# A change to a kernel

A Trainium2 kernel in raw Bass. Each change is traced through the code before it is run; then its result is given, and at the end why.

## The inputs

From the reference program:

~~~python
kernel_name = 'mk_gnn_resnorm_d4_gnn_r32_3bca52'
~~~

The reference program's inputs, by name, type and shape:

~~~text
x: float32 [3125, 128]
src: int32 [100000]
dst: int32 [100000]
edge_attr_16: float32 [100000, 16]
edge_attr_32: float32 [100000, 32]
edge_type_9: int32 [100000]
L0_gnn_Wl1: float32 [128, 128]
L0_gnn_bl1: float32 [128]
L0_gnn_Wr1: float32 [128, 128]
L0_gnn_Wl2: float32 [128, 128]
L0_gnn_bl2: float32 [128]
L0_gnn_Wr2: float32 [128, 128]
L1_gnn_W_msg: float32 [128, 128]
L1_gnn_b_msg: float32 [128]
L1_gnn_edge_embed: float32 [9, 128]
L1_gnn_W_ih: float32 [384, 128]
L1_gnn_W_hh: float32 [384, 128]
L1_gnn_b_ih: float32 [384]
L1_gnn_b_hh: float32 [384]
L2_gnn_vn_emb: float32 [1, 128]
L2_gnn_conv_edge_w: float32 [3, 16, 128]
L2_gnn_conv_edge_b: float32 [3, 128]
L2_gnn_conv_w1: float32 [3, 128, 256]
L2_gnn_conv_b1: float32 [3, 256]
L2_gnn_conv_w2: float32 [3, 256, 128]
L2_gnn_conv_b2: float32 [3, 128]
L2_gnn_bn_gamma: float32 [3, 128]
L2_gnn_bn_beta: float32 [3, 128]
L2_gnn_vn_w1: float32 [2, 128, 256]
L2_gnn_vn_b1: float32 [2, 256]
L2_gnn_vn_g1: float32 [2, 256]
L2_gnn_vn_be1: float32 [2, 256]
L2_gnn_vn_w2: float32 [2, 256, 128]
L2_gnn_vn_b2: float32 [2, 128]
L2_gnn_vn_g2: float32 [2, 128]
L2_gnn_vn_be2: float32 [2, 128]
L3_gnn_Wl0: float32 [128, 128]
L3_gnn_bl0: float32 [128]
L3_gnn_Wr0: float32 [128, 128]
L3_gnn_br0: float32 [128]
L3_gnn_We0: float32 [32, 128]
L3_gnn_att0: float32 [4, 32]
L3_gnn_b0: float32 [128]
L3_gnn_g0: float32 [128]
L3_gnn_be0: float32 [128]
L3_gnn_Wl1: float32 [128, 128]
L3_gnn_bl1: float32 [128]
L3_gnn_Wr1: float32 [128, 128]
L3_gnn_br1: float32 [128]
L3_gnn_We1: float32 [32, 128]
L3_gnn_att1: float32 [4, 32]
L3_gnn_b1: float32 [128]
L3_gnn_g1: float32 [128]
L3_gnn_be1: float32 [128]
L3_gnn_Wl2: float32 [128, 128]
L3_gnn_bl2: float32 [128]
L3_gnn_Wr2: float32 [128, 128]
L3_gnn_br2: float32 [128]
L3_gnn_We2: float32 [32, 128]
L3_gnn_att2: float32 [1, 128]
L3_gnn_b2: float32 [128]
L3_gnn_g2: float32 [128]
L3_gnn_be2: float32 [128]
~~~

## The kernel

This version passes the check below. Parts that the changes do not touch are left out, as marked.

~~~python
import concourse.bass as bass
from concourse import mybir
from contextlib import ExitStack
F32, I32 = mybir.dt.float32, mybir.dt.int32
ALU, ACT, AX = mybir.AluOpType, mybir.ActivationFunctionType, mybir.AxisListType
P = 128
D = 128
N, E = 3125, 100000
TILES = -(-N // P)
NP = TILES * P
CH = 4
GE = CH * P
GROUPS = -(-E // GE)
CHUNKS = GROUPS * CH
EP = GROUPS * GE
STEPS = GROUPS + TILES - 1
RING = 8
PEEL = 12
NSG = STEPS + 4
NSP = STEPS + 12
BF16, F16 = mybir.dt.bfloat16, mybir.dt.float16
TYPES = 9
# ... lines 23 to 28 left out
AHEAD = 7
# ... lines 30 to 35 left out
BANKS = len(BLOCKS)
# ... lines 37 to 42 left out
def stages():
# ... lines 44 to 78 left out
    for l in range(3):
        yield from pieces(("pe", f"gat {l} transpose"), ("act", f"gat {l} transposed"), ("pe", f"gat {l} left"),
                          ("dve", f"gat {l} left out"), ("pe", f"gat {l} right"), ("dve", f"gat {l} right out"),
                          ("act", f"gat {l} right part 0"), ("dve", f"gat {l} right rest 1"),
                          ("act", f"gat {l} right part 1"), ("dve", f"gat {l} right rest 2"),
                          ("act", f"gat {l} right part 2"))
        yield from whole(("dve", f"gat {l} edges"))
        yield from norm(f"gat {l}")
    yield from pieces(("dve", "gat 2 affine"), ("act", "gat 2 relu"))
# ... lines 88 to 92 left out
def build(nc, a, out):
    ctx = ExitStack()
    with ctx:
        def sb(name, shape, dt=F32):
            return ctx.enter_context(nc.sbuf_tensor(name, shape, dt))
        def sem(name):
            return ctx.enter_context(nc.semaphore(name))
# ... lines 100 to 102 left out
        hr = sb("hr", [P, NP])
# ... lines 104 to 110 left out
        halves = sb("halves", [P, TILES, 6])
        st = sb("st", [P, TILES, 2])
        root, rstd = sb("root", [P, TILES]), sb("rstd", [P, TILES])
        eps = sb("eps", [P, 1])
# ... lines 115 to 121 stand in the diff
        pcol = sb("pcol", [P, 3])
        ones = sb("ones", [P, P])
        selcnt = sb("selcnt", [TYPES + 1, 1])
        ends, endi, past_g = hr[:, 2000:2000 + GROUPS], hr[0:TILES - 1, 2200:2200 + GROUPS].bitcast(I32), \
            hr[:, 2400:2400 + GROUPS]
        past, gstep = hr[:, 2600:2600 + NSP], hr[:, 2900:2900 + NSP]
        gl = sb("gl", [P, 1])
        past_b, tstep_b = hr[:, 1100:1100 + STEPS_B], hr[:, 1300:1300 + STEPS_B]
# ... lines 130 to 153 left out
        rows_i = hr[0:CROWS, 0:RW].bitcast(I32)
        rows_f = w2[0:CROWS, 0:RW]
        pen = w2[0:CROWS, RW:2 * RW]
        arena = sb("rows_and_onehots", [P, 2 * RING * CH * D])
# ... lines 158 to 164 stand in the diff
        OHB8 = [xr[:, i * CB * P // 2:(i + 1) * CB * P // 2].bitcast(BF16) for i in range(2)]
        far8 = xr[:, CB * P:2 * CB * P]
        counts = [arena[:, i * COUNTED:(i + 1) * COUNTED] for i in range(2)]
        by_target = [w1[:, :], w2[:, :]]
        by_source = [arena[:, 0:NP], arena[:, NP:2 * NP], hr[:, :]]
        ADJ = [w1[:, :], w2[:, :], arena[:, 0:NP], arena[:, NP:2 * NP]]
        ea1 = [sb(f"ea1{i}", [65, P]) for i in range(4)]
        pn = [sb(f"pn{i}", [16, P]) for i in range(RING)]
        ea4 = [hr[:, i * P:(i + 1) * P] for i in range(RING)]
        WT = [hr[:, RING * P + i * CH * 132:RING * P + (i + 1) * CH * 132] for i in range(2)]
        spare = [w[:, k * 512:(k + 1) * 512] for w in (w1, w2) for k in range(6)]
# ... lines 176 to 182 stand in the diff
        segrhs = sb("segrhs", [P, CH * 5])
        segout = [sb(f"segout{i}", [P, CH * 5]) for i in range(2)]
        sval = sb("sval", [P, 16])
        smx = sb("smx", [P, 4])
# ... lines 187 to 189 left out
        delta = sb("delta", [P, 16])
        fall = sb("fall", [P, 16])
# ... lines 192 to 199 left out
        W = {}
# ... lines 201 to 207 left out
            n = a[k].shape[1]
            W[k] = sb("r_" + k, [P, n])
            loads.append((W[k][:, :], a[k].to_broadcast([P, n])))
# ... lines 211 to 220 stand in the diff
        loaded = sem("loaded")
        lists_in = sem("lists_in")
        stored = sem("stored")
        dlink = sem("dlink")
        alink = sem("alink")
        plink = sem("plink")
        fcopy = sem("fcopy")
        n_loads, n_lists = len(loads) + 1, 6
        gathered = [sem(f"gathered{q}") for q in range(RING)]
        edge_rows_in = [sem(f"edge_rows{q}") for q in range(RING)]
        pairs_begun = sem("pairs_begun")
        lists_made, groups_landed = sem("lists_made"), sem("groups_landed")
        source_onehot, source_used = sem("source_onehot"), sem("source_used")
        local_targets, far_targets, target_onehot = sem("local_targets"), sem("far_targets"), sem("target_onehot")
        bank_counted, bank_added, counts_out = sem("bank_counted"), sem("bank_added"), sem("counts_out")
# ... lines 236 to 241 stand in the diff
        before = dict(rows=0, listed=0, gathered=[0] * RING)
        def sems(name, *kinds, rows=0):
            d = {k: sem(f"{name}_{k}") for k in ("onehot", "scattered", "added", *kinds)}
            d["gathered"], d["gathered before"] = gathered, list(before["gathered"])
            used = [-(-(GROUPS - q) // RING) for q in range(RING)]
            d["landed"], d["passes before"] = groups_landed, len(EDGES)
            before["gathered"] = [b + 16 * CH * k for b, k in zip(before["gathered"], used)]
            d["listed"], d["listed before"] = lists_made, before["listed"]
            before["listed"] += GROUPS // 2 + 1
            if rows:
                d["edge_data"], d["rows"], d["rows before"] = edge_rows_in, rows, before["rows"]
                before["rows"] += 16 * rows * NSG // RING
            EDGES.append(name)
            return d
# ... lines 256 to 265 stand in the diff
        def begin(eng, name):
            if TURNS[name]:
                eng.wait_ge(turn, TURNS[name])
            if PIECES[name]:
                for p in range(len(COLS)):
                    eng.wait_ge(piece[p], PIECES[name])
# ... lines 272 to 279 left out
        PASS_TABLES = (*[f"gin {l} edges" for l in range(3)],
                       *[f"gat {l} edges" for l in range(3)])
        IN_TABLE = {name: STORES + 16 * len(COLS) * (k + 1) for k, name in enumerate(PASS_TABLES)}
        block = ctx.enter_context(nc.Block())
        def held(eng, semaphore, value):
            if not (isinstance(value, int) and value < 1):
                eng.wait_ge(semaphore, value)
        def on(s):
            return not isinstance(s, int) or s >= 0
        def walk(eng, body, ahead=0, rounds=1, each_turn=None):
            for s in range(-ahead, PEEL):
                body(s, s % RING)
            span = rounds * RING
            with eng.Fori(0, (STEPS - PEEL) // span) as j:
                if each_turn:
                    each_turn()
                for k in range(PEEL, PEEL + span):
                    body(j * span + k, k % RING)
        def rows_landed(s, u, S):
            n = S["rows"]
            return (s - u) * (16 * n // RING) + (16 * n + S["rows before"])
        def by_twos(eng, body):
            for s in range(2):
                body(s, s)
            with eng.Fori(1, STEPS_B // 2) as j:
                for u in range(2):
                    body(j * 2 + u, u)
# ... lines 307 to 309 left out
        def _(sp):
# ... lines 311 to 319 left out
            def store(made, x, dst):
                for p, (c, w) in enumerate(COLS):
                    sp.wait_ge(piece[p], PIECES[made] + 1)
# ... lines 323 to 336 stand in the diff
                    for u in range(RING):
                        load(j * RING + u, u)
            sp.wait_ge(turn, TURNS["step order"] + 1)
# ... lines 340 to 342 left out
            begin(sp, "adjacency")
            sp.sem_inc(counts_out, 1)
            for t in range(TILES):
# ... lines 346 to 351 left out
                sp.dma_start(adjacency[t * P:(t + 1) * P, :], arena[:, bass.ds(at, NP)]).then_inc(counts_out, 16)
                sp.dma_start(type_counts[:, t * (TYPES + 1):(t + 1) * (TYPES + 1)],
                             arena[:, bass.ds(at + NP, TYPES + 1)]).then_inc(counts_out, 16)
            begin(sp, "sage 1 edges")
            sp.wait_ge(counts_out, FLUSH * TILES + 1)
            for t in range(TILES + 1):
                if t < TILES:
                    held(sp, blocks_turned, BANKS * (t - 1))
# ... lines 360 to 364 left out
            for k, name in enumerate(SUMS):
                begin(sp, name)
                for t in range(TILES):
                    i = k * TILES + t
                    held(sp, summed_up, TILES + i - len(ADJ) + 1 if i >= len(ADJ) else 0)
# ... lines 370 to 386 stand in the diff
                    sp.dma_start(out[c:c + w].rearrange("(t p) f -> p t f", p=P),
                                 res[:, c:c + w].rearrange("p (t f) -> p t f", f=D)).then_inc(stored, 16)
                else:
                    assert w == P
                    sp.dma_start(out[c:N], res[0:N - c, c:c + w]).then_inc(stored, 16)
            sp.wait_ge(stored, IN_TABLE["gat 2 edges"] + 16 * len(COLS))
        @block.gpsimd
        def _(pool):
# ... lines 395 to 400 left out
            for m in (ident, ones, selcnt):
# ... lines 402 to 411 left out
            link(pool.affine_select(out=ident[:, :], in_=ident[:, :], compare_op=ALU.not_equal, fill=1.0, base=0,
# ... lines 413 to 422 left out
            def order_fields(s):
                g = pool.value_load(group_i[0:1, bass.ds(s, 1)], min_val=0, max_val=GROUPS - 1)
                pool.tensor_copy(fields[:, bass.ds(s * 16, 16)], packed[:, bass.ds(g * 16, 16)]).then_inc(fcopy, 1)
# ... lines 426 to 429 left out
            for S, name in zip(ALL, EDGES):
                pool.wait_ge(stored, IN_TABLE[name])
                def list_rows(k, slot, S=S):
                    pool.tensor_copy(idx8[slot][:, :], src_g[:, bass.ds(k * 2 * CH, 2 * CH)]).then_inc(S["listed"], 1)
# ... lines 434 to 440 left out
                def announce(k, slot, S=S):
# ... lines 442 to 445 left out
                    pool.sem_inc(S["landed"], 2)
                def fetch_groups(k, slot, S=S, list_rows=list_rows, fetch_rows=fetch_rows, announce=announce):
                    if not (isinstance(k, int) and k < RING // 2):
                        done = pool.value_load(taken_i[0:1, bass.ds(k * 2 + (1 - RING), 1)], min_val=1, max_val=STEPS)
                        pool.wait_ge(S["weighted"] if "weighted" in S else S["summed"], done)
                        pool.sem_inc(pairs_begun, 1)
# ... lines 452 to 468 left out
        def _(act):
# ... lines 470 to 476 left out
            def root_of(name):
                for p, _, ts in pieces(name):
                    act.activation(root[:, ts.start:ts.stop], st[:, ts.start:ts.stop, 1], ACT.Sqrt,
                                   bias=eps[:, 0:1]).then_inc(piece[p], 1)
            def out_of_psum(name, dst, func=ACT.Copy, **more):
                for p, cs, _ in pieces(name):
                    if func == ACT.Copy:
                        act.copy(dst[:, cs], ps[:, cs]).then_inc(piece[p], 1)
                    else:
                        act.activation(dst[:, cs], ps[:, cs], func, **more).then_inc(piece[p], 1)
            def order_fields(s):
                g = act.value_load(group_i[0:1, bass.ds(s, 1)], min_val=0, max_val=GROUPS - 1)
                act.copy(fields[:, bass.ds(s * 16, 16)], packed[:, bass.ds(g * 16, 16)]).then_inc(fcopy, 1)
# ... lines 490 to 494 left out
            def target_onehots(s, u):
                act.wait_ge(local_targets, s + 1)
                held(act, target_onehot, s)
                for c in range(CB):
                    act.activation(far8[:, c * P:(c + 1) * P], iota_d[:, :], ACT.Abs, scale=-1.0,
                                   bias=local_dst[u][:, c:c + 1]).then_inc(far_targets, 1)
                act.wait_ge(far_targets, s * CB + CB)
                held(act, bank_counted, s * PARTS - PARTS)
                act.activation(OHB8[u], far8, ACT.Relu, scale=-1.0, bias=1.0).then_inc(target_onehot, 1)
            by_twos(act, target_onehots)
            out_of_psum("x transposed", ht)
            begin(act, "type counts out")
            for c, w in COLS:
                m = act.copy(cnt[:, c:c + w], ps[0:TYPES + 1, c:c + w])
            m.then_inc(turn, 1)
            begin(act, "sage 1 edges")
            for t in range(TILES):
# ... lines 512 to 514 left out
                for b in range(BANKS):
                    act.wait_ge(blocks_turned, BANKS * t + b + 1)
                    act.copy(by_source[t % 3][:, columns_of(b)], ps[:, columns_of(b)]).then_inc(blocks_copied, 1)
            for l in (1, 2):
                if l == 1:
                    act.wait_ge(turned_stored, 16 * TILES)
                for p, cs, _ in pieces(f"sage {l} relu"):
                    act.activation(hr[:, cs], w1[:, cs], ACT.Relu).then_inc(piece[p], 1)
# ... lines 523 to 526 left out
            out_of_psum("gru r gate", w1, ACT.Sigmoid, bias=gbias[:, 0:1])
            for p, cs, _ in pieces("gru n"):
                act.activation(w1[:, cs], w1[:, cs], ACT.Tanh, bias=W["col_L1_gnn_b_ih"][:, 2:3]).then_inc(piece[p], 1)
            out_of_psum("gru z gate", w2, ACT.Sigmoid, bias=gbias[:, 1:2])
            root_of("gru norm root")
            out_of_psum("gru transposed", ht, ACT.Identity, bias=vn[:, 0:1])
            for l in range(3):
                out_of_psum(f"gin {l} rows out", hr)
                S = GIN[l]
                begin(act, f"gin {l} edges")
# ... lines 537 to 544 stand in the diff
                        v = act.activation(vm[:, k:k + 1], ps[:, 512 * k:512 * k + 1], ACT.Relu,
                                           scale=vs1[:, 2 * l + k:2 * l + k + 1], bias=vb1[:, 2 * l + k:2 * l + k + 1])
                    v.then_inc(turn, 1)
                    stage(f"gin {l} virtual down out")
                    act.activation(vt[:, :], ps[:, 0:1], ACT.Relu, scale=vs2[:, l:l + 1],
                                   bias=vb2[:, l:l + 1]).then_inc(turn, 1)
                for k in range(2):
                    out_of_psum(f"gin {l} up {k} out", w2 if k == 0 else hr, ACT.Relu,
                                bias=W["col_L2_gnn_conv_b1"][:, 2 * l + k:2 * l + k + 1])
                out_of_psum(f"gin {l} down out", w1, ACT.Relu if l < 2 else ACT.Identity,
                            scale=bnv[:, 2 * l:2 * l + 1], bias=bnv[:, 2 * l + 1:2 * l + 2])
            root_of("gin norm root")
            for l in range(3):
                H = HEADS[l]
                C = D // H
                S = GAT[l]
                if l == 0:
                    out_of_psum("gat 0 transposed", ht)
                else:
                    out_of_psum(f"gat {l} transposed", ht, ACT.Relu, scale=W[f"col_L3_gnn_g{l - 1}"][:, 0:1],
                                bias=W[f"col_L3_gnn_be{l - 1}"][:, 0:1])
                for k in range(3):
                    for p, cs, ts in pieces(f"gat {l} right part {k}"):
                        act.copy(right_parts[:, k, ts.start:ts.stop],
                                 w1[:, cs].rearrange("p (t f) -> p t f", f=D)).then_inc(piece[p], 1)
                begin(act, f"gat {l} edges")
                act.wait_ge(stored, IN_TABLE[f"gat {l} edges"])
                def body(s, u, S=S, H=H, C=C, KH=CH * H):
                    if on(s):
                        act.wait_ge(S["max_drop"], s + 1)
                        act.activation(scl[u % 2][:, 0:H], mdif[u % 2][:, 0:H], ACT.Exp).then_inc(S["scale"], 1)
                        act.wait_ge(S["delta"], s + 1)
                        act.activation(fall[:, 0:KH], delta[:, 0:KH], ACT.Relu, scale=-1.0).then_inc(S["fall"], 1)
# ... lines 578 to 588 stand in the diff
                    held(act, S["onehot"], s + AHEAD)
                    for c in range(CH):
# ... lines 591 to 597 stand in the diff
                walk(act, body, AHEAD, rounds=13)
                root_of(f"gat {l} norm root")
            for p, cs, _ in pieces("gat 2 relu"):
                act.activation(w1[:, cs], w1[:, cs], ACT.Relu).then_inc(piece[p], 1)
            root_of("last norm root")
        @block.tensor
        def _(pe):
            def stage(name):
                assert ENGINE[name] == "pe"
                begin(pe, name)
# ... lines 608 to 610 left out
            def transpose_all(name, x):
                for p, _, ts in pieces(name):
                    for t in ts:
                        m = pe.transpose(ps[:, t * P:(t + 1) * P], x[:, t * P:(t + 1) * P], ident[:, :])
# ... lines 615 to 625 left out
            def scatter(s, u, S):
                if not (isinstance(s, int) and s < 2):
# ... lines 628 to 635 left out
            pe.matmul(bank(0, NSP), ones[0:TILES - 1, :], past[0:TILES - 1, :], start=True, stop=True).then_inc(turn, 1)
            begin(pe, "adjacency")
            def count_edges(s, u):
                pe.wait_ge(target_onehot, s + 1)
                for pair in range(0, CB, 2):
                    pe.wait_ge(source_onehot, s * CB + (pair + 2))
                    for b in range(PARTS):
                        if pair == 0 and not (isinstance(s, int) and s < 1):
                            pe.wait_ge(bank_added, s * PARTS + (b + 1 - PARTS))
                        for c in (pair, pair + 1):
                            to = ps[:, columns_of(b)] if b < BANKS else bank(BANKS, TYPES + 1)
                            of = SOH[c][:, columns_of(b)] if b < BANKS else TOHB[u][:, c, :]
# ... lines 648 to 676 left out
            for t in range(TILES):
# ... lines 678 to 681 left out
                sum_tile(bank(BANKS, P), res, by_source[t % 3])
            def sum_rows(name, x):
                begin(pe, name)
                for t in range(TILES):
# ... lines 686 to 688 left out
                    sum_tile(bank(i % 4, P), x, ADJ[i % len(ADJ)])
            for l in (1, 2):
                if l == 2:
                    sum_rows("sage 2 edges", hr)
                rows_of(f"sage {l} neighbours", agg, W[f"L0_gnn_Wl{l}"][:, :])
                rows_of(f"sage {l} self", ht, W[f"L0_gnn_Wr{l}"][:, :])
                transpose_all(f"sage {l} transpose", hr if l == 1 else res)
            sum_rows("gru edges", res)
# ... lines 697 to 702 left out
            transpose_all("gru state rows", hr)
            transpose_all("gru transpose", res)
            for l in range(3):
                transpose_all(f"gin {l} rows", ht)
                S = GIN[l]
                begin(pe, f"gin {l} edges")
                def project(s, u, S=S, l=l):
                    pe.wait_ge(S["edge_data"][u], rows_landed(s, u, S))
                    if not (isinstance(s, int) and s < 2):
                        pe.wait_ge(S["summed"], s - 1)
# ... lines 713 to 723 stand in the diff
                    for k in range(2):
                        m = pe.matmul(ps[:, 512 * k:512 * k + 1], W["L2_gnn_vn_w1"][:, (2 * l + k) * D:(2 * l + k + 1) * D],
                                      vsum[:, :], start=True, stop=True)
                    m.then_inc(turn, 1)
                    stage(f"gin {l} virtual down")
# ... lines 729 to 734 left out
                for k in range(2):
                    features_of(f"gin {l} up {k}", (up[k], w1))
                features_of(f"gin {l} down", (down[0], w2), (down[1], hr))
            transpose_all("gin transpose", w1)
            for l in range(3):
                H = HEADS[l]
                C = D // H
                KH = CH * H
                S = GAT[l]
                transpose_all(f"gat {l} transpose", res if l == 0 else w1)
                rows_of(f"gat {l} left", ht, W[f"L3_gnn_Wl{l}"][:, :])
                rows_of(f"gat {l} right", ht, W[f"L3_gnn_Wr{l}"][:, :])
                begin(pe, f"gat {l} edges")
                term = [bank(1), bank(2)]
                score_t, scan_back, seg_max = bank(3, P, KH), bank(4, KH + CH), bank(5, CH * (H + 1))
                max_of_edge, sums = bank(6, KH), bank(7, H * (C + 1))
                def project(s, u, S=S, l=l):
                    t = pe.value_load(tile_i[0:1, bass.ds(s, 1)], min_val=0, max_val=TILES - 1)
                    right = [xrb[:, bass.ds(t * (3 * D) + k * D, D)] for k in range(3)]
# ... lines 754 to 763 stand in the diff
                    if on(s):
                        pe.wait_ge(S["new_max"], s + 1)
                        for c in range(CH):
                            m = pe.matmul(max_of_edge[:, c * H:(c + 1) * H], OHT[u][:, c * P:(c + 1) * P],
                                          mnew[:, 0:H], start=True, stop=True)
                        m.then_inc(S["max_of_edge"], 1)
                    if on(s + 2):
# ... lines 771 to 786 stand in the diff
                            m = pe.matmul(seg_max[:, c * (H + 1):(c + 1) * (H + 1)],
                                          OH[(u + 2) % RING][:, c * P:(c + 1) * P],
                                          segrhs[:, c * (H + 1):(c + 1) * (H + 1)], start=True, stop=True)
                        m.then_inc(S["seg_max"], 1)
                    if on(s + 3):
                        pe.wait_ge(S["score"], s + 4)
                        pe.transpose(score_t, score[(u + 3) % 4][:, 0:KH], ident[:, :]).then_inc(S["score_t"], 1)
                    if on(s):
                        pe.wait_ge(S["weighted"], s + 1)
                        held(pe, S["added"], s)
                        for c in range(CH):
                            m = pe.matmul(sums, OH[u][:, c * P:(c + 1) * P],
                                          WT[u % 2][:, c * H * (C + 1):(c + 1) * H * (C + 1)],
                                          start=(c == 0), stop=(c == CH - 1))
                        m.then_inc(S["scattered"], 1)
                walk(pe, body, AHEAD, rounds=13)
        @block.vector
        def _(dve):
# ... lines 805 to 810 left out
            def stage(name):
                assert ENGINE[name] == "dve"
                begin(dve, name)
# ... lines 814 to 835 left out
            def one_hot(s, u, S):
                dve.tensor_tensor(OH[u][:, :].rearrange("p (c d) -> p c d", d=P),
                                  dloc[:, bass.ds(s * CH, CH)][:, :, None].to_broadcast([P, CH, P]),
                                  targets[:, None, :].to_broadcast([P, CH, P]), ALU.is_equal).then_inc(S["onehot"], 1)
            def finish(S):
                dve.wait_ge(S["landed"], GROUPS * (1 + S["passes before"]))
                for q in range(RING):
                    if "rows" in S:
                        dve.wait_ge(S["edge_data"][q], rows_landed(NSG - RING + q, q, S))
                dve.wait_ge(S["added"], STEPS)
                dve.sem_inc(turn, 1)
# ... lines 847 to 896 left out
            def order_fields(s):
                g = dve.value_load(group_i[0:1, bass.ds(s, 1)], min_val=0, max_val=GROUPS - 1)
                dve.tensor_copy(fields[:, bass.ds(s * 16, 16)], packed[:, bass.ds(g * 16, 16)]).then_inc(fcopy, 1)
# ... lines 900 to 922 left out
                                       V["bn_beta"][:, l:l + 1], ALU.add))
            for scale, bias, g, b, be in ((vs1, vb1, "vn_g1", "vn_b1", "vn_be1"), (vs2, vb2, "vn_g2", "vn_b2", "vn_be2")):
                link(dve.tensor_scalar(scale[:, :], V[g][:, :], INV, None, ALU.mult))
# ... lines 926 to 932 stand in the diff
            link(dve.memset(counts[1], 0.0))
            def add_counts(s, u):
                if not (isinstance(s, int) and s < 1):
                    done = dve.value_load(tile_b[0:1, bass.ds(s - 1, 1)], min_val=0, max_val=TILES - 1)
                    dve.wait_ge(counts_out, done * FLUSH + 1)
                for b in range(PARTS):
                    cs = columns_of(b) if b < BANKS else slice(NP, COUNTED)
                    counted = ps[:, cs] if b < BANKS else bank(BANKS, TYPES + 1)
                    dve.wait_ge(bank_counted, s * PARTS + (b + 1))
                    dve.scalar_tensor_tensor(out=counts[u][:, cs], in0=counts[1 - u][:, cs], scalar=keep[:, bass.ds(s, 1)],
                                             in1=counted, op0=ALU.mult, op1=ALU.add).then_inc(bank_added, 1)
            def source_onehots(s, u):
                g = dve.value_load(group_b[0:1, bass.ds(s, 1)], min_val=0, max_val=GROUPS_B - 1)
                lists = packed[:, bass.ds(g * (4 * CB), 4 * CB)].rearrange("p (h f c) -> p h f c", h=2, f=4)
                held(dve, target_onehot, s - 1)
                dve.tensor_scalar(local_dst[u][:, :].rearrange("p (h c) -> p h c", h=2), lists[:, :, 1],
                                  first_node[:, bass.ds(s, 1)], None, ALU.subtract).then_inc(local_targets, 1)
                held(dve, bank_counted, s * PARTS - PARTS)
# ... lines 951 to 954 left out
                for c in range(CB):
                    if c == CB - 2 and not (isinstance(s, int) and s < 1):
                        add_counts(s - 1, 1 - u)
                    if c % 2 == 0 and c < CB - 2:
                        held(dve, source_used, s * 3 + (c // 2 - 2))
                    dve.tensor_scalar(SOH[c], node_ids, packed[:, bass.ds(g * (4 * CB) + (c // CH * 16 + c % CH), 1)], None,
# ... lines 961 to 964 left out
            dve.sem_inc(turn, 1)
            def sums_of(name):
                stage(name)
                first = 0 if name not in SUMS else TILES * (1 + SUMS.index(name))
                for t in range(TILES):
                    dve.wait_ge(summed_up, first + t + 1)
                    summed = bank((first + t - TILES) % 4, P) if first else bank(BANKS, P)
                    dve.tensor_copy(agg[:, t * P:(t + 1) * P], summed).then_inc(sums_out, 1)
                dve.wait_ge(sums_out, first + TILES)
                dve.sem_inc(turn, 1)
            def add_sums(s, u, S):
# ... lines 976 to 980 left out
                dve.tensor_tensor(w, w, bank(u % 2, P), ALU.add).then_inc(S["added"], 1)
# ... lines 982 to 1005 left out
            for p, cs, _ in pieces("gru state"):
                link(dve.tensor_tensor(hr[:, cs], ht[:, cs], w1[:, cs], ALU.subtract))
                link(dve.tensor_tensor(hr[:, cs], hr[:, cs], w2[:, cs], ALU.mult))
                dve.tensor_tensor(hr[:, cs], hr[:, cs], w1[:, cs], ALU.add).then_inc(piece[p], 1)
# ... lines 1010 to 1013 left out
            for l in range(3):
                S = GIN[l]
                stage(f"gin {l} edges")
# ... lines 1017 to 1021 left out
                def add_term(s, u, S=S):
                    need = dve.value_load(need_i[0:1, bass.ds(s, 1)], min_val=1, max_val=GROUPS)
                    at = dve.value_load(slot_i[0:1, bass.ds(s, 1)], min_val=0, max_val=(RING - 1) * CH * D)
                    dve.wait_ge(S["landed"], need + S["passes before"] * GROUPS)
                    dve.wait_ge(S["projected"], s + 1)
                    dve.tensor_tensor(rows[u], Gall[:, bass.ds(at, CH * D)], bank(2 + u % 2),
                                      ALU.add).then_inc(S["summed"], 1)
                one_hot(0, 0, S)
                add_term(0, 0)
                def body(s, u, S=S, add_term=add_term):
                    one_hot(s + 1, (u + 1) % RING, S)
                    add_term(s + 1, (u + 1) % RING)
# ... lines 1034 to 1039 stand in the diff
                    stage(f"gin {l} virtual node")
                    dve.tensor_tensor(vn[:, :], vn[:, :], vt[:, :], ALU.add).then_inc(turn, 1)
                for p, cs, _ in pieces(f"gin {l} add"):
                    dve.tensor_tensor(w1[:, cs], agg[:, cs], ht[:, cs], ALU.add).then_inc(piece[p], 1)
                for p, cs, _ in pieces(f"gin {l} residual"):
# ... lines 1045 to 1049 left out
            for p, cs, ts in pieces("gin norm stats"):
                link(dve.tensor_tensor(w1[:, cs], ps[:, cs], res[:, cs], ALU.add))
                row_stats(p, ts, w1)
            norm_out("gin norm out", res, w1)
            slot_of = [dve.alloc_register(f"slot_of_step{u}") for u in range(RING)]
            tile_of = [dve.alloc_register(f"tile_of_step{u}") for u in range(RING)]
            for l in range(3):
                H = HEADS[l]
                C = D // H
                KH = CH * H
                HC = H * (C + 1)
                S = GAT[l]
                for p, cs, ts in pieces(f"gat {l} left out"):
                    dve.tensor_tensor(tiled(hr[:, cs]), tiled(ps[:, cs]), per_row(f"L3_gnn_bl{l}", len(ts)),
                                      ALU.add).then_inc(piece[p], 1)
                for p, cs, ts in pieces(f"gat {l} right out"):
                    dve.tensor_tensor(tiled(w1[:, cs]), tiled(ps[:, cs]), per_row(f"L3_gnn_br{l}", len(ts)),
                                      ALU.add).then_inc(piece[p], 1)
                for k in (1, 2):
                    for p, cs, ts in pieces(f"gat {l} right rest {k}"):
# ... lines 1070 to 1075 left out
                term = [bank(1), bank(2)]
                score_t, scan_back, seg_max = bank(3, P, KH), bank(4, KH + CH), bank(5, CH * (H + 1))
                max_of_edge, sums = bank(6, KH), bank(7, HC)
# ... lines 1079 to 1085 left out
                def chunk_max(s, u):
                    so = by_chunk(segout[u % 2][:, 0:CH * (H + 1)])
                    dve.wait_ge(S["seg_out"], s + 1)
# ... lines 1089 to 1116 left out
                def add_terms(s, u):
                    dve.wait_ge(S["landed"], needed[u] + S["passes before"] * GROUPS)
                    dve.wait_ge(S["projected"], s + 1)
                    dve.tensor_tensor(msg[u % 2], rows_of_step(u), term[u % 2],
                                      ALU.add).then_inc(S["summed"], 1)
                def scan(s, u):
                    dve.wait_ge(S["score_t"], s + 1)
                    dve.tensor_tensor_scan(out=scanned[0:KH, :], data0=pn[u][0:KH, :], data1=score_t, initial=-BIG,
                                           op0=ALU.add, op1=ALU.max).then_inc(S["scanned"], 1)
                def leak(s, u):
                    dve.wait_ge(S["summed"], s + 1)
                    dve.scalar_tensor_tensor(out=lk[u % 2], in0=msg[u % 2], scalar=0.2, in1=msg[u % 2], op0=ALU.mult,
                                             op1=ALU.max).then_inc(S["leaky"], 1)
                def attend(s, u):
                    dve.wait_ge(S["leaky"], s + 1)
                    x = lk[u % 2].rearrange("p (c f) -> p c f", f=D)
                    dve.tensor_tensor(x, x, att[:, None, :].to_broadcast([P, CH, D]), ALU.mult).then_inc(S["attended"], 1)
                def sum_scores(s, u):
                    dve.wait_ge(S["attended"], s + 1)
                    dve.tensor_reduce(by_chunk(score[u % 4][:, 0:KH], True),
                                      lk[u % 2].rearrange("p (c h k) -> p c h k", c=CH, h=H), AX.X,
                                      ALU.add).then_inc(S["score"], 1)
                def below_max(s, u):
                    dve.wait_ge(S["max_of_edge"], s + 1)
                    dve.tensor_tensor(by_chunk(delta[:, 0:KH]), by_chunk(score[u % 4][:, 0:KH], True),
                                      by_chunk(max_of_edge), ALU.subtract).then_inc(S["delta"], 1)
# ... lines 1143 to 1147 left out
                def rescale(s, u):
                    w = agg[:, bass.ds(tile_at(u) * HC, HC)]
                    held(dve, S["added"], s)
                    dve.wait_ge(S["scale"], s + 1)
                    wh = w.rearrange("p (h c) -> p h c", h=H)
                    dve.tensor_tensor(wh, wh, scl[u % 2][:, 0:H, None].to_broadcast([P, H, C + 1]),
                                      ALU.mult).then_inc(S["rescaled"], 1)
                def take_sums(s, u):
                    w = agg[:, bass.ds(tile_at(u) * HC, HC)]
                    dve.wait_ge(S["rescaled"], s + 1)
                    dve.wait_ge(S["scattered"], s + 1)
                    dve.tensor_tensor(w, w, sums, ALU.add).then_inc(S["added"], 1)
                def weigh(s, u):
                    dve.wait_ge(S["weight"], s + 1)
                    wt = WT[u % 2][:, 0:KH * (C + 1)].rearrange("p (k c) -> p k c", c=C + 1)
                    dve.tensor_tensor(wt[:, :, 0:C],
                                      rows_of_step(u).rearrange("p (k c) -> p k c", c=C),
                                      wt[:, :, C:C + 1].to_broadcast([P, KH, C]), ALU.mult).then_inc(S["weighted"], 1)
# ... lines 1166 to 1169 left out
                def body(s, u):
                    for work, k in closing:
                        if on(s - 1 + k):
                            work(s - 1 + k, (u - 1 + k) % RING)
                        if work in fetches:
                            fetch, k = fetches[work]
                            if on(s + k):
                                fetch(s + k, (u + k) % RING)
                    for work, k in begins:
                        if on(s + k):
                            work(s + k, (u + k) % RING)
                walk(dve, body, AHEAD, rounds=13)
                for work, k in closing:
# ... lines 1183 to 1189 stand in the diff
                av = agg[:, 0:TILES * HC].rearrange("p (t h c) -> p t h c", h=H, c=C + 1)
                for p, cs, ts in pieces(f"gat {l} norm stats"):
                    at = slice(ts.start, ts.stop)
                    rd = rden[:, at, 0:H]
# ... lines 1194 to 1201 left out
                norm_out(f"gat {l} norm out", w1, w1)
            for p, cs, ts in pieces("gat 2 affine"):
# ... lines 1204 to 1264 left out
~~~

## The check

Each version is built for the chip and then run in the instruction-level simulator with its race detector on. The run must end, and the outputs must be finite and agree with the reference within bounds. A version can fail by a data race, a semaphore race, a deadlock, NaN or inf, wrong values, a read of memory that it has not written, or a refusal by the build. The simulator fills memory that was never written with NaN and refuses most reads of bytes that still belong to an earlier tile.

## Change 1, to the kernel above

~~~diff
--- before.py
+++ after.py
@@ -115,7 +115,6 @@
         rden = sb("rden", [P, TILES, 4])
         mx = sb("mx", [P, TILES * 4])
         ident = sb("ident", [P, P])
-        identb = sb("identb", [P, P], BF16)
         iota_d = sb("iota_d", [P, P])
         iota_t = sb("iota_t", [P, TYPES])
         iota_s = sb("iota_s", [P, NSP])
@@ -158,7 +157,6 @@
         Gall = arena[:, 0:RING * CH * D]
         G = [Gall[:, i * CH * D:(i + 1) * CH * D] for i in range(RING)]
         OH = [arena[:, (RING + i) * CH * P:(RING + i + 1) * CH * P] for i in range(RING)]
-        OHB = [sb(f"OHB{i}", [P, CH * P], BF16) for i in range(2)]
         TOHB = [sb(f"TOHB{i}", [P, CB, TYPES + 1], BF16) for i in range(2)]
         local_dst = [sb(f"local_dst{i}", [P, CB]) for i in range(2)]
         SOH = [x[:, i * HALF:(i + 1) * HALF].bitcast(BF16) for x in (w2, hr, ht, agg) for i in range(2)]
@@ -176,7 +174,10 @@
         rows = spare[0:RING]
         OHT, msg, lk = spare[0:RING], spare[RING:RING + 2], spare[RING + 2:RING + 4]
         far = hr[:, 2080:2080 + CH * P]
-        OHTB = [hr[:, 2592 + i * 256:2592 + (i + 1) * 256].bitcast(BF16) for i in range(2)]
+        OHTB = ([hr[:, 2592 + i * 256:2592 + (i + 1) * 256].bitcast(BF16) for i in range(2)]
+                + [sb(f"OHTB{i}", [P, CH * P], BF16)[:, :] for i in (2, 3)])
+        turned32 = spare[RING:RING + 2]
+        turned16 = [spare[RING + 2][:, i * 256:(i + 1) * 256].bitcast(BF16) for i in range(2)]
         idx8 = [sb(f"idx8{i}", [P, 2 * CH], I32) for i in range(RING)]
         score = [sb(f"score{i}", [P, 16]) for i in range(4)]
         scanned = sb("scanned", [20, P])
@@ -211,10 +212,11 @@
         ps = ctx.enter_context(nc.psum_tensor("ps", [P, 4096], F32))
         def bank(i, n=512, p=P):
             return ps[0:p, 512 * i:512 * i + n]
-        turned = bank(0, CH * P // 2).bitcast(BF16)
         table = nc.dram_tensor("node_table", (NP, D), F32, kind="Internal").ap()
         adjacency = nc.dram_tensor("adjacency", (TILES * P, NP), F32, kind="Internal").ap()
         adjacency_t = nc.dram_tensor("adjacency_turned", (TILES * P, NP), F32, kind="Internal").ap()
+        onehots32 = nc.dram_tensor("turned_onehots_f32", (NSG * P, CH * P), F32, kind="Internal").ap()
+        onehots16 = nc.dram_tensor("turned_onehots_bf16", (NSG * P, CH * P), BF16, kind="Internal").ap()
         pen_rows = nc.dram_tensor("penalty_rows", (GROUPS * 16, P), F32, kind="Internal").ap()
         turn = sem("turn")
         piece = [sem(f"piece{p}") for p in range(len(COLS))]
@@ -236,6 +238,9 @@
         blocks_turned, blocks_copied, turned_stored = sem("blocks_turned"), sem("blocks_copied"), sem("turned_stored")
         counts_in = [sem(f"counts_in{i}") for i in range(len(ADJ))]
         summed_up, sums_out = sem("summed_up"), sem("sums_out")
+        onehots_turned, onehots_copied, onehots_stored = (sem("onehots_turned"), sem("onehots_copied"),
+                                                          sem("onehots_stored"))
+        rows_begun = sem("rows_begun")
         PARTS = BANKS + 1
         FLUSH = 32
         FIRST_IN = [16 * len(range(i, TILES, 2)) if i < 2 else 0 for i in range(len(ADJ))]
@@ -256,10 +261,10 @@
         EDGES = []
         SUMS = ("sage 2 edges", "gru edges")
         GIN = [sems(f"gin {l} edges", "projected", "summed", "rectified", rows=1) for l in range(3)]
-        GAT = [sems(f"gat {l} edges", "turned", "onehot_t", "projected", "summed", "leaky", "attended", "score",
+        GAT = [sems(f"gat {l} edges", "projected", "summed", "leaky", "attended", "score",
                     "score_t", "scanned", "scan_back", "seg_rhs", "seg_max", "seg_out", "chunk_max", "step_max",
                     "new_max", "max_drop", "kept",
-                    "far", "scale", "max_of_edge", "delta", "fall", "weight", "weighted", "rescaled", rows=2)
+                    "far", "scale", "max_of_edge", "delta", "fall", "weight", "weighted", "rescaled", rows=4)
                for l in range(3)]
         ALL = [*GIN, *GAT]
         HEADS = [4, 4, 1]
@@ -323,14 +328,22 @@
                     t = c // P
                     sp.dma_start(dst[t * P:t * P + w].rearrange("(t p) f -> p t f", p=P),
                                  x[:, c:c + w].rearrange("p (t f) -> p t f", f=D)).then_inc(stored, 16)
-            def edge_rows(S, l_at, depth, parts):
+            def store_turned(s, u):
+                row = s * P if isinstance(s, int) else sp.snap(s * P)
+                held(sp, onehots_copied, s + 1)
+                sp.sem_inc(rows_begun, 1)
+                for to, staged in ((onehots32, turned32), (onehots16, turned16)):
+                    sp.dma_start(to[bass.ds(row, P), :], staged[u % 2]).then_inc(onehots_stored, 16)
+            def edge_rows(S, l_at, depth, parts, then=None):
                 sp.wait_ge(stored, IN_TABLE[l_at])
                 def load(s, u):
                     g = sp.value_load(group_i[0:1, bass.ds(s, 1)], min_val=0, max_val=GROUPS - 1)
                     held(sp, S["projected"], s - depth + 1)
                     if "scanned" in S:
                         held(sp, S["scanned"], s - RING + 1)
-                    parts(g, u)
+                    parts(g, u, s)
+                    if then:
+                        then(s, u)
                 for u in range(RING):
                     load(u, u)
                 with sp.Fori(1, NSG // RING) as j:
@@ -370,17 +383,30 @@
                     sp.dma_start(ADJ[i % len(ADJ)], adjacency_t[t * P:(t + 1) * P, :]).then_inc(counts_in[i % len(ADJ)], 16)
             for l in range(3):
                 store(f"gin {l} rows out", hr, table)
-                def gin_parts(g, u, l=l):
+                def gin_parts(g, u, s, l=l):
                     sp.dma_start(ea1[u % 4][0:64, :], a["ea16"][bass.ds(g * 64, 64), :]).then_inc(GIN[l]["edge_data"][u], 16)
-                edge_rows(GIN[l], f"gin {l} edges", 4, gin_parts)
+                def turned_parts(s, u):
+                    if not isinstance(s, int) or s >= 6:
+                        store_turned(s - 6, u - 6)
+                edge_rows(GIN[l], f"gin {l} edges", 4, gin_parts, turned_parts if l == 0 else None)
+                if l == 0:
+                    for s in range(NSG - 6, STEPS):
+                        store_turned(s, s)
+                    for s in range(STEPS, NSG):
+                        for to, staged in ((onehots32, turned32), (onehots16, turned16)):
+                            sp.dma_start(to[s * P:(s + 1) * P, :], staged[0]).then_inc(onehots_stored, 16)
             for l in range(3):
                 store(f"gat {l} left out", hr, table)
                 H = HEADS[l]
-                def gat_parts(g, u, l=l, H=H):
+                if l == 0:
+                    sp.wait_ge(onehots_stored, 32 * NSG)
+                def gat_parts(g, u, s, l=l, H=H):
                     sp.dma_start(ea4[u][:, :], a["ea32"][bass.ds(g * P, P), :]).then_inc(GAT[l]["edge_data"][u], 16)
                     sp.dma_start(pn[u][0:CH * H, :],
                                  pen_rows[bass.ds(g * 16, CH * H), :]).then_inc(GAT[l]["edge_data"][u], 16)
-                edge_rows(GAT[l], f"gat {l} edges", RING, gat_parts)
+                    for of, to in ((onehots16, OHTB[u % 4]), (onehots32, OHT[u])):
+                        sp.dma_start(to, of[bass.ds(s * P, P), :]).then_inc(GAT[l]["edge_data"][u], 16)
+                edge_rows(GAT[l], f"gat {l} edges", 4, gat_parts)
             for p, (c, w) in enumerate(COLS):
                 sp.wait_ge(piece[p], PIECES["last norm out"] + 1)
                 if c + w <= N:
@@ -537,8 +563,20 @@
                 def rectify(s, u, S=S):
                     act.wait_ge(S["summed"], s + 1)
                     act.activation(rows[u], rows[u], ACT.Relu).then_inc(S["rectified"], 1)
+                def copy_turned(s, u):
+                    act.wait_ge(onehots_turned, s + 1)
+                    held(act, onehots_stored, (s - 1) * 32)
+                    act.copy(turned32[u % 2], bank(4 + u % 2))
+                    act.copy(turned16[u % 2], bank(4 + u % 2)).then_inc(onehots_copied, 1)
+                def body(s, u, rectify=rectify, copies=l == 0):
+                    rectify(s + 1, (u + 1) % RING)
+                    if copies and on(s - 1):
+                        copy_turned(s - 1, u - 1)
                 rectify(0, 0)
-                walk(act, lambda s, u, r=rectify: r(s + 1, (u + 1) % RING), rounds=13)
+                walk(act, body, rounds=13)
+                if l == 0:
+                    copy_turned(STEPS - 1, STEPS - 1)
+                    act.wait_ge(onehots_stored, 32 * NSG)
                 if l < 2:
                     stage(f"gin {l} virtual up out")
                     for k in range(2):
@@ -578,11 +616,6 @@
                         act.wait_ge(S["fall"], s + 1)
                         wt = WT[u % 2][:, 0:KH * (C + 1)].rearrange("p (k c) -> p k c", c=C + 1)
                         act.activation(wt[:, :, C], fall[:, 0:KH], ACT.Exp, scale=-1.0).then_inc(S["weight"], 1)
-                    if on(s + 5):
-                        act.wait_ge(S["turned"], s + 6)
-                        act.copy(OHT[(u + 5) % RING], turned)
-                        held(act, S["projected"], s + 4)
-                        act.copy(OHTB[(u + 1) % 2], turned).then_inc(S["onehot_t"], 1)
                     if on(s + 2):
                         act.wait_ge(S["seg_max"], s + 3)
                         act.copy(segout[u % 2][:, 0:CH * (H + 1)], bank(5, CH * (H + 1))).then_inc(S["seg_out"], 1)
@@ -591,7 +624,6 @@
                         act.activation(far[:, c * P:(c + 1) * P], iota_d[:, :], ACT.Abs, scale=-1.0,
                                        bias=dloc[:, bass.ds((s + AHEAD) * CH + c, 1)]).then_inc(S["far"], 1)
                     act.wait_ge(S["far"], (s + AHEAD + 1) * CH)
-                    act.activation(OHB[(u + AHEAD) % 2][:, :], far, ACT.Relu, scale=-1.0, bias=1.0)
                     held(act, S["scattered"], s)
                     act.activation(OH[(u + AHEAD) % RING][:, :], far, ACT.Relu, scale=-1.0,
                                    bias=1.0).then_inc(S["onehot"], 1)
@@ -713,11 +745,16 @@
                     pe.matmul(bank(2 + u % 2), ea1[u % 4][:, :], W["L2_conv_edge"][:, l * CH * D:(l + 1) * CH * D],
                               start=True, stop=True).then_inc(S["projected"], 1)
                 project(0, 0)
-                def body(s, u, S=S, project=project):
+                def body(s, u, S=S, project=project, turns=l == 0):
                     project(s + 1, (u + 1) % RING)
                     pe.wait_ge(S["onehot"], s + 1)
                     pe.wait_ge(S["rectified"], s + 1)
                     scatter(s, u, S).then_inc(S["scattered"], 1)
+                    if turns:
+                        held(pe, onehots_copied, s - 1)
+                        for c in range(CH):
+                            m = pe.transpose(bank(4 + u % 2)[:, c * P:(c + 1) * P], OH[u][:, c * P:(c + 1) * P], ident[:, :])
+                        m.then_inc(onehots_turned, 1)
                 walk(pe, body, rounds=13)
                 if l < 2:
                     stage(f"gin {l} virtual up")
@@ -754,10 +791,9 @@
                     pe.wait_ge(S["edge_data"][u], rows_landed(s, u, S))
                     held(pe, S["summed"], s - 1)
                     pe.matmul(term[u % 2], ea4[u], W[f"L3_gnn_We{l}"][:, :], start=True, stop=False)
-                    pe.wait_ge(S["onehot_t"], s + 1)
                     for c in range(CH):
                         for k in range(3):
-                            m = pe.matmul(term[u % 2][:, c * D:(c + 1) * D], OHTB[u % 2][:, c * P:(c + 1) * P],
+                            m = pe.matmul(term[u % 2][:, c * D:(c + 1) * D], OHTB[u % 4][:, c * P:(c + 1) * P],
                                           right[k], start=False, stop=(c == CH - 1 and k == 2))
                     m.then_inc(S["projected"], 1)
                 def body(s, u, S=S, H=H, C=C, KH=KH, project=project):
@@ -771,16 +807,10 @@
                         pe.wait_ge(S["scanned"], s + 3)
                         pe.matmul(scan_back, scanned[0:KH + CH, :], ident[0:KH + CH, 0:KH + CH], start=True,
                                   stop=True).then_inc(S["scan_back"], 1)
-                    if on(s + 5):
-                        pe.wait_ge(S["onehot"], s + 6)
-                        held(pe, S["onehot_t"], s + 5)
-                        for c in range(CH):
-                            m = pe.transpose(turned[:, c * P:(c + 1) * P], OHB[(u + 1) % 2][:, c * P:(c + 1) * P],
-                                             identb[:, :])
-                        m.then_inc(S["turned"], 1)
                     if on(s + 4):
                         project(s + 4, (u + 4) % RING)
                     if on(s + 2):
+                        pe.wait_ge(S["onehot"], s + 3)
                         pe.wait_ge(S["seg_rhs"], s + 3)
                         held(pe, S["seg_out"], s + 2)
                         for c in range(CH):
@@ -926,7 +956,6 @@
                 link(dve.tensor_tensor(bias[:, :], V[b][:, :], scale[:, :], ALU.mult))
                 link(dve.tensor_tensor(bias[:, :], bias[:, :], V[be][:, :], ALU.add))
             link(dve.tensor_tensor(gbias[:, :], V_gru[0][:, 0:2], V_gru[1][:, 0:2], ALU.add))
-            dve.tensor_copy(identb[:, :], ident[:, :])
             dve.tensor_copy(vn[:, :], V["vn_emb"][:, :]).then_inc(turn, 1)
             stage("adjacency")
             dve.wait_ge(stored, STORES)
@@ -1034,6 +1063,8 @@
                     add_sums(s, u, S)
                 walk(dve, body, rounds=13)
                 dve.wait_ge(S["rectified"], STEPS + 1)
+                if l == 0:
+                    dve.wait_ge(onehots_copied, STEPS)
                 dve.wait_ge(S["added"], STEPS)
                 finish(S)
                 if l < 2:
@@ -1183,7 +1214,7 @@
                     work(STEPS - 1 + k, (STEPS - 1 + k) % RING)
                 rescale(STEPS - 1, (STEPS - 1) % RING)
                 take_sums(STEPS - 1, (STEPS - 1) % RING)
-                for k, more in (("projected", 4), ("turned", 5), ("onehot_t", 5), ("onehot", AHEAD), ("seg_out", 2),
+                for k, more in (("projected", 4), ("onehot", AHEAD), ("seg_out", 2),
                                 ("score_t", 3), ("scan_back", 2)):
                     dve.wait_ge(S[k], STEPS + more)
                 finish(S)
~~~

### Trace

1. Hunks in order.
 - `identb`, `OHB` go: about 256 B and 2 × 1024 B per partition freed.
 - `OHTB` grows to four slots: two in `hr[:, 2592:3104]`, two new bf16 tensors of 1024 B each. `turned32 = spare[8:10]`; `turned16` is two 256-word halves of `spare[10]`.
 - PSUM view `turned` (bank 0) goes; DRAM `onehots32`, `onehots16` of NSG*128 rows appear.
 - Four semaphores: `onehots_turned`, `onehots_copied`, `onehots_stored`, `rows_begun`.
 - GAT kinds `turned`, `onehot_t` go; `rows=4`.
 - SP: `store_turned`, a `then` hook, stores in gin 0, loads into `OHTB[u % 4]`, `OHT[u]` in each gat layer, depth RING to 4.
 - ACT: `copy_turned` in gin 0; gat copies and the OHB activation go.
 - PE: transposes into banks 4, 5 in gin 0; gat transposes go; `onehot` wait moves to the segmented maximum.
 - DVE: end waits change.

2. Sizes. TILES = 25, NP = 3200, GROUPS = 196, STEPS = 220, NSG = 224, NSP = 232. Walk: PEEL = 12, (220-12)/104 = 2 trips, so s covers 12..219. SBUF: +2048 B for OHTB, -2304 B freed. No growth. DRAM 224*128 rows: offsets up to 223*128+128 = 28672 rows, in bounds.

3. `spare`: `w[:, k*512]` for w1 k = 0..5, then w2 k = 0..5. `rows = spare[0:8]` are w1 0..5 and w2 0..1. `turned32` = w2[1024:2048], `turned16` = w2[2048:2560]. In gin 0 edges, does anything else use w2? `up 0 out` writes w2 after the edge stage; `pen`/`rows_f` are set-up. The DVE end waits `onehots_copied >= STEPS`, so copying has ended, but stores read `turned32` later. ACT waits `onehots_stored >= 32*NSG` before its own `up 0 out` into w2, so that order holds. In gin 0, w1 comes from DVE `gin add`, which touches w1 only, not the staged region.

4. PE gin 0 body at s: `held(pe, onehots_copied, s - 1)`, bank 4+s%2. Transpose s overwrites bank of s-2, whose copy is number s-1. Right. Do banks 4/5 serve others? project uses banks 2,3; `add_sums` uses bank u%2 (0,1). Clean. The transposes read `OH[u]` after `onehot >= s+1`. OH slot reuse: DVE `one_hot(s+1, ...)` rewrites the slot of step s-7. What holds it behind PE's transposes of s-7? DVE at body s runs `add_sums(s-1 or s)`, which waits on `scattered`; the scatter of step s-1 is a later PE instruction than the transposes of s-2, and matmuls complete in program order by the Trainium skill's TensorE page. `add_term(s)`, run in the body before, waits `projected >= s+1`, equally later. So OH[s-7] is read before it is rewritten, and the simulator sees completed same-engine PE work behind a semaphore increment.

5. At the last step, s = 219, the transpose follows `scattered`. `finish` waits `added`, but DVE first waits `onehots_copied >= 220`, which follows all transposes. So `arena` is free for later stages. Good.

6. ACT `copy_turned(s)`: waits `onehots_turned >= s+1`, `held(onehots_stored, (s-1)*32)`. At s the slot u%2 was used by s-2, whose store is number s-1; stores through s-2 add (s-1)*32. Is the threshold exact? The total increments possible by the time: store_turned(s-1) requires `onehots_copied >= s`, i.e. copy s-1 done, which precedes copy s on ACT. So store s-1 may be in flight while ACT waits for (s-1)*32: up to s*32 can be issued, and partial increments from store s-1 can make up for those missing from store s-2. That is the hazard of the Trainium skill's DMA page, where two DMAs in flight share one semaphore.

7. Test whether SP orders them. `store_turned(s-1)` waits `onehots_copied >= s`. ACT copy s-1 itself held at (s-2)*32, so store s-2 need not have landed. SP issues store s-2 after copy s-2, and store s-1 after copy s-1 with no wait on store s-2. So in flight: two DMAs of s-2 and two of s-1, all on `onehots_stored`. The wait at (s-1)*32 can be met by 32 from: s-2's first DMA 16, s-1's pieces 16, with s-2's second still writing out. Example s = 2: wait 32; stores 0 and 1 could both be issued: 64 possible increments. Does copy 1 need store 0? `held(..., 0)` does not wait. Copies 0 and 1 finish, SP issues four DMAs, and 32 may come from onehots32 of step 0 and onehots32 of step 1 while the `turned16[0]` read is outstanding. Then `act.copy(turned16[0])` races.

8. Does another line order it? SP store path: `load(s,u)` runs `parts` then `store_turned(s-6)`. `load` waits `held(sp, S["projected"], s-3)`; no wait on `onehots_stored`. `rows_begun` is only incremented in the printed lines; line ranges left out on pool or SP are unchanged by the diff, so nothing waits on it. No other ordering exists. The passing code's own per-stream semaphores (`counts_in[i]`, `gathered[q]`, `edge_rows_in[q]`) are per slot, while `counts_out` and `stored` are shared. `turned_stored` and `stored` are waited for at full totals as far as printed.

9. Is `counts_out` a counterexample, a shared wait that passes? DVE `counts_out >= done*FLUSH+1` with two DMAs of 16 per tile. There SP's wait lines for a tile are left out, and the double buffer alternates by step, so the cases cannot be compared.

10. SP timing: could SP be so far behind that one store is always in flight? SP's `load(s)` for s waits `projected >= s-3`, then store s-6. PE runs at most two transposes ahead of copies; ACT copy s waits for store s-2 only. Steady state lets store s-1 be issued while s-2 is still in flight. A detector working by ordering, not time, sees the wait satisfiable by different increments.

11. Deadlock question: SP in `load(s)` holds for `projected >= s-3`, meaning project s-4 done; then waits copy s-6. project s-4 is in PE body s-5, preceded by transposes s-6. Copy s-6 needs store s-8, issued earlier. PE body s-5 needs `onehots_copied >= s-6`, i.e. copy s-7, needing store s-9. Closed, no cycle. Tail: Fori covers to s = 223, stores to 217; then `range(218, 220)`, then 4 filler rows of `staged[0]`: 224*32 total. Filler reads after copy 219 (no writer follows). Index `u - 6` negative: (u-6)%2 parity is right. `copy_turned(s - 1, u - 1)` parity right.

12. GAT reads: `rows=4` gives 64 per slot per step: (s-u)*8+64, right for 8 slots. Loads of step s wait `projected >= s-3`: OHTB slot of s-4 free after project s-4. OHT[u] of s-8 is read by `max_of_edge` matmul of s-8. `scanned >= s-7` and `projected >= s-3` give project s-4, in PE body s-8. Within that body the max_of_edge matmul precedes `project(s+4)`, so the read has finished. OHT[u] write follows. Landing: max_of_edge reads after project's wait on the same slot. OHTB 0/1 in hr columns 2592..3104; WT spans 1024..2080, far 2080..2592: disjoint. First loads write hr only after `store` of hr: SP's `wait_ge(stored, IN_TABLE)` covers. w1 (OHT) first read elsewhere: `right part` copies precede by piece waits of the `edges` begin; SP's `begin` is not printed in this path, and `store(made)` waits only `left out`. OHT 0..5 lie in w1, which `right out` writes and `right part`/`right rest` read.

13. What holds the first OHT loads behind those? `load(u, u)` for u < 4 has `held(projected, ≤0)`, printed as no wait. `edge_rows` waits only `stored`. The hr loads needed only the table store. So SP may write `OHT[0]` = w1[:, 0:512] while DVE writes `right out` into w1 and ACT reads it. Lines after `store`'s DMA are printed; `begin` is absent from `edge_rows`. Does the table store imply it? It follows `left out` only, and "right" comes later in `pieces`.

14. The GAT loads u = 0..3 therefore have no order against `dve.tensor_tensor(tiled(w1[:, cs]), ...)` in `right out` nor `act.copy(right_parts..., w1[:, cs])`. `value_load(group_i)` gives no order. For l = 0 the extra `onehots_stored` wait is long satisfied. This is an unordered write-write and write-read pair on every schedule.

15. Weighing: the unordered w1 access in gat 0 and the shared `onehots_stored` wait both stand. The second is met earlier, already at gin 0 step 2, and its nature is a wait that increments of different DMAs can meet. It also resembles a detector's semaphore-race rule, though queue order on SP may lead the simulator to count the increments in order. The w1 overlap is a data race by plain ordering, independent of how increments are treated. A data race is the firmer forecast, with a semaphore race as the alternative.

Verdict before the run: it fails with a data race (chance of passing: 12 in 100).

### Result

The version failed with a semaphore race.

~~~text
SemaphoreRace: Activation (I-10539) waits for semaphore $153 onehots_stored >= 32, which can be met by SP (I-1293) (incremented it to 16), SP (I-1294) (incremented it to 32) and also by SP (I-1314) (incremented it to 48), SP (I-1315) (incremented it to 64): on hardware the wait may pass after either.
~~~

## Trying a fix

Step 7 found it: I-10539 is the wait in `copy_turned` for `onehots_stored >= 32`; I-1293 and I-1294 are store 0, I-1314 and I-1315 store 1. Each staging slot needs its own count. Steps 13 and 14 hold too: SP must wait before loading `OHT`.

~~~diff
--- before.py
+++ after.py
@@ -239,6 +239,6 @@
         counts_in = [sem(f"counts_in{i}") for i in range(len(ADJ))]
         summed_up, sums_out = sem("summed_up"), sem("sums_out")
-        onehots_turned, onehots_copied, onehots_stored = (sem("onehots_turned"), sem("onehots_copied"),
-                                                          sem("onehots_stored"))
+        onehots_turned, onehots_copied = sem("onehots_turned"), sem("onehots_copied")
+        onehots_stored = [sem(f"onehots_stored{i}") for i in range(2)]
         rows_begun = sem("rows_begun")
         PARTS = BANKS + 1
@@ -334,5 +334,5 @@
                 sp.sem_inc(rows_begun, 1)
                 for to, staged in ((onehots32, turned32), (onehots16, turned16)):
-                    sp.dma_start(to[bass.ds(row, P), :], staged[u % 2]).then_inc(onehots_stored, 16)
+                    sp.dma_start(to[bass.ds(row, P), :], staged[u % 2]).then_inc(onehots_stored[u % 2], 16)
             def edge_rows(S, l_at, depth, parts, then=None):
                 sp.wait_ge(stored, IN_TABLE[l_at])
@@ -395,10 +395,11 @@
                     for s in range(STEPS, NSG):
                         for to, staged in ((onehots32, turned32), (onehots16, turned16)):
-                            sp.dma_start(to[s * P:(s + 1) * P, :], staged[0]).then_inc(onehots_stored, 16)
+                            sp.dma_start(to[s * P:(s + 1) * P, :], staged[0]).then_inc(onehots_stored[s % 2], 16)
             for l in range(3):
                 store(f"gat {l} left out", hr, table)
                 H = HEADS[l]
                 if l == 0:
-                    sp.wait_ge(onehots_stored, 32 * NSG)
+                    for i in range(2):
+                        sp.wait_ge(onehots_stored[i], 16 * NSG)
                 def gat_parts(g, u, s, l=l, H=H):
                     sp.dma_start(ea4[u][:, :], a["ea32"][bass.ds(g * P, P), :]).then_inc(GAT[l]["edge_data"][u], 16)
@@ -407,4 +408,5 @@
                     for of, to in ((onehots16, OHTB[u % 4]), (onehots32, OHT[u])):
                         sp.dma_start(to, of[bass.ds(s * P, P), :]).then_inc(GAT[l]["edge_data"][u], 16)
+                begin(sp, f"gat {l} edges")
                 edge_rows(GAT[l], f"gat {l} edges", 4, gat_parts)
             for p, (c, w) in enumerate(COLS):
@@ -566,5 +568,5 @@
                 def copy_turned(s, u):
                     act.wait_ge(onehots_turned, s + 1)
-                    held(act, onehots_stored, (s - 1) * 32)
+                    held(act, onehots_stored[u % 2], (s - u % 2) * 16)
                     act.copy(turned32[u % 2], bank(4 + u % 2))
                     act.copy(turned16[u % 2], bank(4 + u % 2)).then_inc(onehots_copied, 1)
@@ -577,5 +579,6 @@
                 if l == 0:
                     copy_turned(STEPS - 1, STEPS - 1)
-                    act.wait_ge(onehots_stored, 32 * NSG)
+                    for i in range(2):
+                        act.wait_ge(onehots_stored[i], 16 * NSG)
                 if l < 2:
                     stage(f"gin {l} virtual up out")
~~~

Before copy s, its slot has had s // 2 stores of 32, which is `(s - u % 2) * 16`; the next store of that slot follows copy s. Each slot ends at 16 * 224. `begin` on SP puts the `OHT` loads behind every earlier use of w1 and w2, and nothing before that stage needs them. One more semaphore fits beside those the change dropped. Left-out lines remain the main risk. Chance of passing: 82 in 100.

The patched version passed the check.

The run confirms the patched version as a whole, simulated and not run on a chip. The per-slot count cures the reported race. `begin` is meant to order the `OHT` loads as well, but the values of `TURNS` and `PIECES` that it waits for stand in left-out lines, and no run tested that hunk alone. It gives up an overlap: the `ea4`, `pn` and `OHTB` loads now wait for the right-side stages too, though in the printed lines only the loads into w1 need that. `rows_begun` is still raised and no printed line waits on it.

## Why change 1 failed

The rule that decides is the message's: a wait must not be one that different increments can meet. The Trainium skill's DMA page gives the hardware ground: each engine posts its own +1, so a later DMA's early completions can fill an earlier one's count. A later increment is safe when it is ordered after the wait or after the increments counted. Store 1 was ordered after neither; with a count for each slot, the slot's next store follows the copy that waits. Before the change the turned one-hots were not stored to DRAM, and ACT wrote `OHT` itself, after its own `begin`.

A chip can be harmed: copy 2 may overwrite `turned32[0]` or `turned16[0]` while store 0 still reads it, though the harm itself was not run.

The trace in hindsight. Steps 6 to 8 found the reported race, down to s = 2 and the value 32. Step 7's mix is inexact: an engine's +1 lands after all of its earlier writes, so store 1's first DMA cannot count its full 16 while store 0's second is still writing. Engines that run ahead through all four DMAs can make the 32.

Step 15 then went wrong: it wrote that this fault is "met earlier, already at gin 0 step 2", yet forecast the later data race, on the guess that queue order "may lead the simulator to count the increments in order". No code supports that guess, and the message rejects it. The printed order, gin 0 before gat 0, already ranked the two.

Step 9 left `counts_out` undecided and settled nothing.

The second fault, of steps 13 and 14, is likely real but no run showed it: the failing version stopped first, and the patched version has `begin(sp, f"gat {l} edges")` ahead of those loads.

To carry over. When double-buffered DMAs share one completion semaphore, check whether the next slot's DMA can be issued before the wait for the previous one passes. If so, and if that DMA is not ordered after the increments that the wait counts either, the wait is likely a semaphore race. When a data race in a later stage is also suspected, forecast the fault that the run meets first.
